# A change to a kernel

A Trainium2 kernel in Tile for eight cores. Each change is traced through the code before it is run; then its result is given, and at the end why.

## The inputs

From the reference program:

~~~python
kernel_name = 'mk_macaron_d1_jaxref_r4_4761e6'
_drawn_inputs = setup_float32
def setup_float32(seed: int=0):
    np.random.seed(seed)
    _w = jnp.asarray
    def _L0_attn_setup():
        import jax, jax.numpy as jnp
        import numpy as np
        H = 256
        B_SZ = 4
        L = 512
        key = jax.random.key(0)
        ks = jax.random.split(key, 7)
        s_in = 1.0 / np.sqrt(H)
        x = jax.random.normal(ks[0], (B_SZ, L, H), dtype=jnp.float32)
        W_proj = jax.random.uniform(ks[1], (4 * H, H), minval=-s_in, maxval=s_in, dtype=jnp.float32)
        W_delta = jax.random.uniform(ks[2], (H, H), minval=-s_in, maxval=s_in, dtype=jnp.float32)
        b_delta = jax.random.uniform(ks[3], (H,), minval=-s_in, maxval=s_in, dtype=jnp.float32)
        A = 0.02 * jax.random.normal(ks[4], (1, 1, H), dtype=jnp.float32)
        Bp = 0.02 * jax.random.normal(ks[5], (1, H, 1), dtype=jnp.float32)
        D = jnp.ones((1,), dtype=jnp.float32)
        return {'x': x, 'W_proj': W_proj, 'A': A, 'Bp': Bp, 'D': D, 'W_delta': W_delta, 'b_delta': b_delta}
    _L0_attn_in = _L0_attn_setup()
    def _L0_ffn_setup():
        import math
        import jax, jax.numpy as jnp
        import numpy as np
        CAPACITY_FACTOR = 1.25
        key = jax.random.key(0)
        ks = jax.random.split(key, 5)
        B, S, H, F, E = (4, 1024, 256, 256, 32)
        scale_in = 1.0 / math.sqrt(H)
        scale_mid = 1.0 / math.sqrt(F)
        return {'x': jax.random.normal(ks[0], (B, S, H), dtype=jnp.float32), 'w_router': jax.random.normal(ks[1], (H, E), dtype=jnp.float32) * scale_in, 'w_gate': jax.random.normal(ks[2], (E, H, F), dtype=jnp.float32) * scale_in, 'w_up': jax.random.normal(ks[3], (E, H, F), dtype=jnp.float32) * scale_in, 'w_down': jax.random.normal(ks[4], (E, F, H), dtype=jnp.float32) * scale_mid}
    _L0_ffn_in = _L0_ffn_setup()
    _d = {'L0_attn_x': _L0_attn_in['x'], 'L0_attn_W_proj': _L0_attn_in['W_proj'], 'L0_attn_A': _L0_attn_in['A'], 'L0_attn_Bp': _L0_attn_in['Bp'], 'L0_attn_D': _L0_attn_in['D'], 'L0_attn_W_delta': _L0_attn_in['W_delta'], 'L0_attn_b_delta': _L0_attn_in['b_delta'], 'L0_ffn_w_router': _L0_ffn_in['w_router'], 'L0_ffn_w_gate': _L0_ffn_in['w_gate'], 'L0_ffn_w_up': _L0_ffn_in['w_up'], 'L0_ffn_w_down': _L0_ffn_in['w_down']}
    _x0 = _d['L0_attn_x']
    _d['L0_attn_x'] = jax.random.normal(jax.random.fold_in(jax.random.key(0), 1), (8, 2048, 256), dtype=_x0.dtype)
    del _x0
    return _d
def setup_float32(seed=0):
    import zlib
    import numpy as np
    out = dict(_drawn_inputs(seed))
    spreads = {}
    factors = {}
    for name, (base, spread) in spreads.items():
        noise = np.random.default_rng([zlib.crc32(name.encode()), seed]).standard_normal(out[name].shape)
        drawn = base * np.exp(spread * noise) if base else spread * noise
        out[name] = jnp.asarray(drawn.astype(out[name].dtype))
    for name, factor in factors.items():
        out[name] = (out[name] * factor).astype(out[name].dtype)
    return out
def setup_inputs():
    return {k: jnp.asarray(v).astype(jnp.bfloat16) for k, v in setup_float32(0).items()}
~~~

## The kernel

This version passes the check below. Parts that the changes do not touch are left out, as marked.

~~~python
import contextlib
import numpy as np
from concourse import mybir, bass
from concourse.libnrt import (
    PhysicalAddress,
    get_dma_mask_from_physical,
    logical_to_physical_core_id,
)
dt = mybir.dt
AF = mybir.ActivationFunctionType
ALU = mybir.AluOpType
AX = mybir.AxisListType
P, H, E, NT, L = 128, 256, 32, 16, 2048
NG, GT = 4, 4
CAP = 640
OV = 15
MB = 48
FIRST = 16
CUT = CAP // P + 1
RW = H + 4
EPS = 1e-5
F32, BF, I32 = dt.float32, dt.bfloat16, dt.int32
ET = mybir.EngineType
def input_shard_spec():
    return {"L0_attn_x": (("core_a", "core_b", "hbm"), None, None)}
class K:
    pass
LNEXP = "natural_log_exp_and_others"
def load_consts(k):
    nc, cp = k.nc, k.cp
    ident = np.eye(P, dtype=np.float32)
    tri = np.triu(np.ones((P, P), np.float32), 1)
    rev = np.tile((E - np.arange(E)).astype(np.float32), (P, 1))
    pidx = np.arange(P, dtype=np.float32)[:, None]
    eio = np.tile(np.arange(E, dtype=np.float32), (P, 1))
    token = pidx + P * np.arange(NT, dtype=np.float32)
    spare = L + pidx + P * np.arange(MB, dtype=np.float32)
    packed = np.concatenate([ident, tri, rev, pidx, eio, token, spare], 1)
    c = nc.inline_tensor(np.ascontiguousarray(packed), "kconst")
    ct = cp.tile([P, packed.shape[1]], F32, name="ct")
    nc.scalar.dma_start(out=ct[:], in_=c[:, :])
    k.identf = ct[:, 0:P]
    k.rev = ct[:, 2 * P : 2 * P + E]
    k.pidx = ct[:, 2 * P + E : 2 * P + E + 1]
    q = 2 * P + E + 1
    k.eio = ct[:, q : q + E]
    k.token = ct[:, q + E : q + E + NT]
    k.spare = ct[:, q + E + NT : q + E + NT + MB]
    k.ident = cp.tile([P, P], BF, name="ident")
    nc.vector.tensor_copy(k.ident[:], ct[:, 0:P])
    k.tri = cp.tile([P, P], BF, name="tri")
    nc.vector.tensor_copy(k.tri[:], ct[:, P : 2 * P])
    k.ones = cp.tile([P, 512], BF, name="ones")
    nc.vector.memset(k.ones[:], 1.0)
    k.onesf = cp.tile([P, P], F32, name="onesf")
    nc.vector.memset(k.onesf[:], 1.0)
    k.zero = cp.tile([P, GT * E], BF, name="zero")
    nc.vector.memset(k.zero[:], 0.0)
    k.nhalf = cp.tile([P, GT], F32, name="nhalf")
    nc.vector.memset(k.nhalf[:], -0.5)
    k.ln2 = cp.tile([P, 1], F32, name="ln2")
    nc.vector.memset(k.ln2[:], float(np.log(2.0)))
    k.segs = cp.tile([P, E, 8], F32, name="segs")
    nc.vector.memset(k.segs[:], 1.0)
    nc.vector.memset(k.segs[:, :, 0:1], 0.0)
    k.eps = cp.tile([P, 1], F32, name="eps")
    nc.vector.memset(k.eps[:], EPS)
    before = np.zeros((8, P, 16), np.float32)
    for r in range(8):
        before[r, :, :r] = 1.0
        before[r, :, 8 + r] = 1.0
    btab = nc.inline_tensor(before, "kbefore")
    both = cp.tile([P, 16], F32, name="before")
    k.before, k.me = both[:, 0:8], both[:, 8:16]
    pid = nc.sync.partition_id()
    nc.sync.dma_start(
        out=both[:],
        in_=btab[bass.ds(pid, 1), :, :].rearrange("a p r -> (a p) r"),
    )
    wr = cp.tile([P, 2, E], BF, name="wr")
    nc.scalar.dma_start(
        out=wr[:], in_=k.ins["L0_ffn_w_router"].rearrange("(k p) e -> p k e", p=P)
    )
    k.wr = wr
def sp_dma(k, out, in_):
    d = k.nc.sync.dma_start(out=out, in_=in_)
    if k.sp_last is not None:
        after(k, d, k.sp_last)
    k.sp_last = d
def load_expert_weights(k, q, pairs=()):
    for e0 in pairs or (4 * q, 4 * q + 2):
        es = slice(e0, e0 + 2)
        for kk in range(2):
            rows = slice(kk * P, (kk + 1) * P)
            for s, name in ((2 * kk, "L0_ffn_w_gate"), (2 * kk + 1, "L0_ffn_w_up"), (4 + kk, "L0_ffn_w_down")):
                sp_dma(k, k.W[:, es, s, :], k.ins[name][es, rows, :].rearrange("e p f -> p e f"))
def load_blocks(k, f, q):
    xrows = f.xbuf[:, :].rearrange("(e r) h -> r e h", r=L)
    if q == 0:
        f.xbs = [k.sp.tile([P, 16, RW], BF, name=n) for n in ("xlT", "dl")]
    sp_dma(k, f.xbs[q // 4][:, 4 * (q % 4) : 4 * (q % 4) + 4, :].bitcast(I32), xrows[0:P, 4 * q : 4 * q + 4, :])
def after(k, inst, prev):
    k.tc.add_manual_dep(
        inst.ins,
        prev.ins.name,
        mybir.DependencyInfo(mybir.DependencyClass.NoSync, mybir.DependencyReason.DATA),
        reason="phase order",
    )
def layernorm_group(k, src, g, dst, f=None):
    nc, sp = k.nc, k.sp
    st = sp.tile([P, GT, 6], F32, name="ln_st")
    mv = sp.tile([P, GT, 2], F32, name="ln_mv")
    for j in range(GT):
        nc.vector.bn_stats(st[:, j, :], src[:, g * GT + j, :])
        k.aggr = nc.vector.bn_aggr(mv[:, j, :], st[:, j, :])
    rstd = sp.tile([P, GT], F32, name="ln_rstd")
    ve = sp.tile([P, GT], F32, name="ln_ve")
    if f is None:
        nc.vector.tensor_scalar(ve[:], mv[:, :, 1], EPS, None, ALU.add)
        k.pows.append(nc.gpsimd.tensor_tensor(rstd[:], ve[:], k.nhalf[:], ALU.pow))
    else:
        ln = nc.scalar.activation(ve[:], mv[:, :, 1], AF.Ln, bias=k.eps[:])
        if k.behind is not None:
            after(k, ln, k.behind)
        nc.scalar.activation(rstd[:], ve[:], AF.Exp, scale=-0.5)
    nb = sp.tile([P, GT], F32, name="ln_nb")
    nc.vector.scalar_tensor_tensor(nb[:], mv[:, :, 0], -1.0, rstd[:], ALU.mult, ALU.mult)
    for j in range(GT):
        fast = f is not None and f.i == 3 and g == NG - 1 and j == 1
        if not fast and (j % 2 or j and f is not None):
# ... lines 131 to 136 left out
            )
        else:
            (nc.gpsimd if j and g and f is None else nc.vector).tensor_scalar(
                dst[:, g * GT + j, 0:H],
                src[:, g * GT + j, :],
# ... lines 142 to 150 left out
def transpose_group(k, src, g, dst, halves=False):
    nc = k.nc
    tp = k.pp.tile([P, 2, GT, P], BF, name="pA")
# ... lines 154 to 157 left out
    if halves:
        for kk in range(2):
            nc.vector.tensor_copy(dst[:, kk, :], turned[:, kk, :])
        keep_warm(k, 4, "pD", last)
    else:
        k.turned = nc.scalar.copy(dst, turned)
def ffn_route_group(k, f, g):
    nc, sp = k.nc, k.sp
    xnT = sp.tile([P, 2, GT * P], BF, name="xnT")
# ... lines 167 to 169 left out
    lg = k.pp.tile([P, GT, E], F32, name="pB")
# ... lines 171 to 175 left out
    if f.i == 3 and g >= NG - 2:
        keep_warm(k, 5, "pD" if late else "pB", scored)
    ts = slice(g * GT, (g + 1) * GT)
    mx = sp.tile([P, GT], F32, name="mx")
    nc.vector.tensor_reduce(mx[:], lg[:], AX.X, ALU.max)
    ds = sp.tile([P, GT, E], F32, name="ds")
    nc.vector.tensor_tensor(ds[:], lg[:], mx[:].unsqueeze(2).to_broadcast([P, GT, E]), ALU.subtract)
    f.ds = ds
    sc = sp.tile([P, GT, E], F32, name="sc")
# ... lines 185 to 190 left out
    row = sp.tile([P, GT], F32, name="row")
    nc.vector.tensor_scalar(row[:], f.fi[:, ts], -float(L), float(E * L), ALU.mult, ALU.add)
    rk = k.pp.tile([P, GT, E], F32, name="pC")
# ... lines 194 to 227 left out
    rs = sp.tile([P, GT, E], F32, name="rs")
    nc.vector.tensor_tensor(rs[:], rk[:], oh[:, ts, :], ALU.mult)
    rank = sp.tile([P, GT], F32, name="rank")
    nc.vector.tensor_reduce(rank[:], rs[:], AX.X, ALU.add)
    f.routed = nc.vector.tensor_tensor(f.ri[:, ts], row[:], rank[:], ALU.add)
def ffn_gate_group(k, f, g):
    nc, sp = k.nc, k.sp
    t0, ts = g * GT, slice(g * GT, (g + 1) * GT)
    ex = sp.tile([P, GT, E], F32, name="ex")
    se = sp.tile([P, GT], F32, name="se")
# ... lines 238 to 242 left out
    for j in range(GT):
        sc_i = nc.gpsimd.indirect_dma_start(
            out=f.xbuf[:, :],
            out_offset=bass.IndirectOffsetOnAxis(ap=f.ri[:, t0 + j : t0 + j + 1], axis=0),
            in_=f.xn[:, t0 + j, :].bitcast(I32),
            in_offset=None,
        )
        unordered(k, sc_i, f"dispatch{f.i}")
def unordered(k, inst, key):
    k.tc.declare_no_dep(inst.ins, group=key, reason="each token has a row of its own")
    k.tc.add_to_no_dep_group(key, inst.ins)
def every_counts(k, f):
    if not hasattr(f, "every"):
        f.every = k.sp.tile([P, 8, len(f.parts), E], F32, name=f"every{f.i}")
    return f.every[:]
def ffn_counts(k, f):
    nc, sp = k.nc, k.sp
    n = len(f.parts)
    f.cnt = sp.tile([P, 3, E], F32, name=f"cnt{f.i}")
    cps = k.pp.tile([P, n, E], F32, name="pB")
# ... lines 263 to 270 left out
    else:
# ... lines 272 to 274 left out
        f.cnt2 = sp.tile([P, E], F32, name="cnt2")
        nc.vector.tensor_scalar(f.cnt2[:], f.cnt[:, 0, :], float(P - 1), None, ALU.add)
    every_counts(k, f)
def ffn_exchange(k, f, cc):
    inc = cc.remote_dma_broadcast_einops(
        f.every[:], f.sent, remote_sem=cc.sems[0], repeat="R p n e -> S p R n e"
    )
    cc.wait_inc(cc.sems[0], inc, acquire=[f.every[:]])
def ffn_accept(k, f):
    nc, sp = k.nc, k.sp
    tot = f.every[:, :, 0, :]
    prv = sp.tile([P, 8, E], F32, name="prv")
    nc.vector.tensor_tensor(prv[:], tot, k.before.unsqueeze(2).to_broadcast([P, 8, E]), ALU.mult)
    prior = sp.tile([P, E], F32, name="prior")
    nc.vector.tensor_reduce(prior[:], prv[:].rearrange("p r e -> p e r"), AX.X, ALU.add)
    room = sp.tile([P, E], F32, name="room")
    nc.vector.tensor_scalar(room[:], prior[:], -1.0, float(CAP), ALU.mult, ALU.add)
    f.na = sp.tile([P, E], F32, name=f"na{f.i}")
    if not f.skip:
        room2 = sp.tile([P, E], F32, name="room2")
        nc.vector.tensor_scalar(room2[:], prior[:], -1.0, float(CAP + P - 1), ALU.mult, ALU.add)
        f.c1 = sp.tile([P, E], I32, name="c1")
        nc.vector.scalar_tensor_tensor(f.c1[:], room2[:], float(P - 1), f.cnt2[:], ALU.max, ALU.min)
    nc.vector.scalar_tensor_tensor(f.na[:], room[:], 0.0, f.cnt[:, 0, :], ALU.max, ALU.min)
def ffn_late(k, f):
    nc, sp = k.nc, k.sp
    tot = f.every[:, :, 0, :].rearrange("p r e -> p e r")
    second = f.every[:, :, 1, :].rearrange("p r e -> p e r")
    upto = sp.tile([P, E, 8], F32, name="upto")
    after(k, nc.vector.tensor_copy(upto[:], tot), f.mapped)
    nc.vector.tensor_tensor_scan(
        upto[:].rearrange("p e r -> p (e r)"),
        k.segs[:].rearrange("p e r -> p (e r)"),
        upto[:].rearrange("p e r -> p (e r)"),
        0.0,
        ALU.mult,
        ALU.add,
    )
    room = sp.tile([P, E, 8], F32, name="prv")
    nc.vector.tensor_tensor(room[:], second, upto[:], ALU.subtract)
    nc.vector.tensor_scalar(room[:], room[:], float(CAP), 0.0, ALU.add, ALU.max)
    nc.vector.tensor_tensor(room[:], room[:], second, ALU.min)
    f.late = sp.tile([P, 8], I32, name="late")
    nc.vector.tensor_reduce(f.late[:], room[:].rearrange("p e r -> p r e"), AX.X, ALU.max)
    f.mylate = sp.tile([P, 1], I32, name="mylate")
    junk = sp.tile([P, 8], F32, name="junk8")
    nc.vector.tensor_tensor(junk[:], f.late[:], k.me, ALU.mult)
    nc.vector.tensor_reduce(f.mylate[:], junk[:], AX.X, ALU.max)
def ffn_map(k, f, na):
    nc, sp = k.nc, k.sp
    V, NB = E, f.most
    if f.skip:
        f.c1 = sp.tile([P, V], I32, name="c1")
        nc.vector.tensor_scalar(f.c1[:], na, 127.0, None, ALU.add)
    c1 = f.c1
    c2 = sp.tile([P, V], I32, name="c2")
    nc.vector.tensor_scalar(c2[:], c1[:], 7, None, ALU.arith_shift_right)
    if f.skip:
        nb = sp.tile([P, V], F32, name="nb")
        nc.vector.tensor_scalar(nb[:], c2[:], -float(f.skip), 0.0, ALU.add, ALU.max)
    else:
        nb = c2
    cum = sp.tile([P, V], F32, name="cum")
    nc.vector.tensor_tensor_scan(cum[:], k.ones[:, 0:V], nb[:], 0.0, ALU.mult, ALU.add)
    f.tot = sp.tile([P, 1], I32, name=f"tot{f.i}")
    nc.vector.tensor_copy(f.tot[:], cum[:, V - 1 : V])
    def col(name):
        return sp.tile([P, 1], F32, name=name)
    done, eo, bo, no = sp.tile([P, V], F32, name="done"), col(f"eo{f.i}"), col("bo"), col("no")
    nc.vector.scalar_tensor_tensor(done[:], cum[:], k.pidx, k.ones[:, 0:V], ALU.is_le, ALU.mult, accum_out=eo[:])
    dm = sp.tile([P, V], F32, name="dm")
    nc.vector.scalar_tensor_tensor(dm[:], done[:], float(P), nb[:], ALU.mult, ALU.mult, accum_out=bo[:])
    dn = sp.tile([P, V], F32, name="dn")
# ... lines 348 to 352 left out
    dc, co = sp.tile([P, V], F32, name="dc"), col("co")
# ... lines 354 to 356 left out
    vals = sp.tile([P, 4], F32, name="vals")
# ... lines 358 to 364 left out
    f.oe = sp.tile([P, NB], I32, name=f"oe{f.i}")
    nc.vector.tensor_copy(f.oe[:], mp[:, 0, :])
    f.from_ = sp.tile([P, NB], I32, name=f"from{f.i}")
    nc.vector.tensor_copy(f.from_[:], mp[:, 1, :])
    f.orow = sp.tile([P, NB], I32, name=f"orow{f.i}")
    nc.vector.tensor_scalar(f.orow[:], mp[:, 1, :], k.pidx, None, ALU.add)
    fresh = sp.tile([P, NB], F32, name="fresh")
    nc.vector.tensor_scalar(fresh[:], mp[:, 2, :], k.pidx, None, ALU.is_le)
    f.live = sp.tile([P, NB], F32, name=f"live{f.i}")
    nc.vector.scalar_tensor_tensor(f.live[:], mp[:, 3, :], k.pidx, fresh[:], ALU.is_gt, ALU.mult)
    f.dead = sp.tile([P, NB], F32, name=f"dead{f.i}")
# ... lines 376 to 379 left out
def spread(k, f, vals, n, bank):
    nc, NB = k.nc, f.most
    dgv = k.sp.tile([P, n, NB], F32, name="dgv")
# ... lines 383 to 388 left out
    mp = k.pp.tile([P, n, NB], F32, name=bank)
# ... lines 390 to 397 left out
def accept_blocks(k, f):
    nc, sp = k.nc, k.sp
    dn = sp.tile([P, E], F32, name="dn")
    no = sp.tile([P, 1], F32, name="no")
    nc.vector.scalar_tensor_tensor(
        dn[:], k.eio[:, 0:E], f.eo[:], f.na[:], ALU.is_equal, ALU.mult, accum_out=no[:]
    )
    va = sp.tile([P, 1], F32, name="va")
    nc.vector.tensor_tensor(va[:], no[:], f.so[:], ALU.subtract)
    mp = spread(k, f, va[:], 1, "pB")
    f.good = sp.tile([P, f.most], F32, name="good")
    nc.vector.tensor_scalar(f.good[:], mp[:, 0, :], k.pidx, None, ALU.is_gt)
def static_rows(k, f, q=None):
    nc, sp = k.nc, k.sp
    if q is None:
        cnt, na = f.cnt[:, 0, :], f.na[:]
        f.slive = sp.tile([P, E], F32, name="slive")
        nc.vector.tensor_scalar(f.slive[:], cnt, k.pidx, None, ALU.is_gt)
        f.sdead = sp.tile([P, E], F32, name="sdead")
        nc.vector.scalar_tensor_tensor(f.sdead[:], cnt, k.pidx, k.spare[:, 0:E], ALU.is_le, ALU.mult)
        f.sgood = sp.tile([P, E], F32, name="sgood")
# ... lines 419 to 421 left out
    xb = f.xbs[q // 4]
    ids = xb[:, ms, H : H + 2].bitcast(I32).rearrange("p e o -> p (e o)")
    gate = xb[:, ms, H + 2 : H + 4].bitcast(F32).rearrange("p e o -> p (e o)")
    if q == 0:
        f.sr, f.si, f.sg = (sp.tile([P, E], d, name=n) for d, n in ((F32, "srow"), (I32, "sidx"), (F32, "sgate")))
    row, si, sg = (v[:, es] for v in (f.sr, f.si, f.sg))
    first = nc.vector.tensor_tensor(row, ids, f.slive[:, es], ALU.mult)
    if q:
        after(k, first, f.last_h)
    nc.vector.tensor_tensor(si, row, f.sdead[:, es], ALU.add)
    last = nc.vector.tensor_tensor(sg, f.sgood[:, es], gate, ALU.mult)
    if q:
        after(k, last, f.last_h)
    return si, sg
def ffn_experts(k, f):
    nc, sp, W = k.nc, k.sp, k.W
    yos = [sp.tile([P, 16, H], BF, name=n) for n in ("cs", "xl")]
    for q in range(8):
        xb = f.xbs[q // 4][:, 4 * (q % 4) : 4 * (q % 4) + 4, :]
        yo = yos[q // 4][:, 4 * (q % 4) : 4 * (q % 4) + 4, :]
        si_, sg_ = static_rows(k, f, q)
        for hf in range(2):
            e0 = 4 * q + 2 * hf
            tp = k.pp.tile([P, 2, 2, P], BF, name="pA")
            for b in range(2):
                for kk in range(2):
                    nc.tensor.transpose(tp[:, kk, b, :], xb[:, 2 * hf + b, kk * P : (kk + 1) * P], k.ident[:])
            xT = sp.tile([P, 2, 2, P], BF, name="xT")
            nc.vector.tensor_copy(xT[:], tp[:])
            gp = k.pp.tile([P, 2, 2, P], F32, name="pB")
            up = k.pp.tile([P, 2, 2, P], F32, name="pC")
            for dst, s in ((gp, 0), (up, 1)):
                for b in range(2):
                    for j in range(2):
                        for kk in range(2):
                            nc.tensor.matmul(
                                dst[:, b, j, :],
                                lhsT=W[:, e0 + b, 2 * kk + s, j * P : (j + 1) * P],
                                rhs=xT[:, kk, b, :],
                                start=kk == 0,
                                stop=kk == 1,
                            )
            si = sp.tile([P, 2, 2, P], BF, name="si")
            nc.scalar.activation(si[:], gp[:], AF.Silu)
            hT = sp.tile([P, 2, 2, P], BF, name="hT")
            ev = nc.vector.tensor_tensor(hT[:], up[:], si[:], ALU.mult)
            yp = k.pp.tile([P, 2, H], F32, name="pD")
            for b in range(2):
                for j in range(2):
                    f.last_mm = nc.tensor.matmul(
                        yp[:, b, :], lhsT=hT[:, b, j, :], rhs=W[:, e0 + b, 4 + j, :], start=j == 0, stop=j == 1
                    )
            for b in range(2):
                f.last_y = nc.scalar.activation(yo[:, 2 * hf + b, :], yp[:, b, :], AF.Copy, scale=sg_[:, 2 * hf + b : 2 * hf + b + 1])
                put = nc.gpsimd.indirect_dma_start(
                    out=f.ybuf[:, :],
                    out_offset=bass.IndirectOffsetOnAxis(ap=si_[:, 2 * hf + b : 2 * hf + b + 1], axis=0),
                    in_=yo[:, 2 * hf + b, :],
                    in_offset=None,
                )
                unordered(k, put, f"combine{f.i}")
            f.last_h = ev
            t = e0 // 2
            bs = nc.vector.tensor_scalar(
                f.base[:, t, :], f.src[:, t, :], f.hs[:, t : t + 1], f.hb[:, t : t + 1], ALU.mult, ALU.add
            )
            after(k, bs, ev)
def ffn_blocks(k, f, sizes, units=()):
    n = f.n
    def rest(i):
        if i < len(sizes):
            with k.tc.If(n > sizes[i - 1]):
                if f.skip and i == 1:
                    ffn_accept(k, f)
                    accept_blocks(k, f)
                if i - 1 < len(units):
                    list(units[i - 1].run())
                else:
                    list(Blocks(k, f, range(sizes[i - 1], sizes[i])).run())
                rest(i + 1)
    rest(1)
def wide(f, o):
    return not f.skip
class Blocks:
    def __init__(self, k, f, todo):
        self.k, self.f, self.todo = k, f, list(todo)
        self.ev, self.xb, self.xT, self.hh, self.to = {}, {}, {}, {}, {}
        self.at, self.begun, self.last = {}, 0, {}
        self.group, self.hT, self.yp = {}, {}, {}
        if not f.skip:
            self.rows = self.numbers(f.from_, ET.SP, E * L - P)
    def numbers(self, tab, engine, top):
        for q in range(0, len(self.todo), 8):
            part = self.todo[q : q + 8]
            if engine == ET.SP and part[0] == 0:
                part = part[1::2]
            step = part[1] - part[0] if len(part) > 1 else 1
            _, regs = self.k.nc.values_load_multi_w_load_instructions(
                tab[0:1, part[0] : part[-1] + 1 : step], engines=[engine], min_val=0, max_val=top
            )
            yield from zip(part, regs)
    def begin(self, n):
        for o in self.todo[self.begun : n]:
            self.head(o)
        self.begun = max(n, self.begun)
    def head(self, o):
        k, f = self.k, self.f
        nc, sp, W = k.nc, k.sp, k.W
        if wide(f, o):
            if o % FIRST == 0:
                f.early = sp.tile([P, FIRST, RW], BF, name="dl")
                f.yos = sp.tile([P, FIRST, H], BF, name="cs")
                f.tos = sp.tile([P, FIRST], I32, name="tos")
            if o % 4 == 0:
                self.group[o] = f.early[:, o % FIRST : o % FIRST + 4, :]
        else:
            self.group[o] = k.yg.tile([P, 1, RW], BF, name="yg")[:]
        self.xb[o] = self.group[o][:, 0, :] if f.skip else self.group[o - o % 4][:, o % 4, :]
        if not f.skip and (o >= 8 or o % 2):
            while o not in self.at:
                n, row = next(self.rows)
                self.at[n] = row
            nc.sync.dma_start(out=self.xb[o].bitcast(I32), in_=f.xbuf[bass.ds(self.at[o], P), :])
        else:
            self.pool_head = nc.gpsimd.indirect_dma_start(
                out=self.xb[o].bitcast(I32),
                out_offset=None,
                in_=f.xbuf[:, :],
                in_offset=bass.IndirectOffsetOnAxis(ap=f.orow[:, o : o + 1], axis=0),
            )
    def first(self, o):
        k, f = self.k, self.f
        nc, sp, W = k.nc, k.sp, k.W
        tp = k.pp.tile([P, 2, P], BF, name="pA")
        for kk in range(2):
            self.keep("pe", nc.tensor.transpose(tp[:, kk, :], self.xb[o][:, kk * P : (kk + 1) * P], k.ident[:]))
        self.xT[o] = sp.tile([P, 2, P], BF, name="xT")
        self.keep("dve", nc.vector.tensor_copy(self.xT[o][:], tp[:]))
        if f.skip or o % 4 == 0:
            n = 1 if f.skip else 4
            os = slice(o, o + n)
            tos = (f.tos[:, o % FIRST : o % FIRST + 4] if wide(f, o) else k.yo4.tile([P, n], I32, name="to")[:])
            row = k.sp.tile([P, n], F32, name="trow")
            ids = self.group[o][:, :, H : H + 2].bitcast(I32).rearrange("p o i -> p (o i)")
            self.keep("dve", nc.vector.tensor_tensor(row[:], ids, f.live[:, os], ALU.mult))
            self.keep("dve", nc.vector.tensor_tensor(tos, row[:], f.dead[:, os], ALU.add))
            for i in range(n):
                self.to[o + i] = tos[:, i : i + 1]
    def second(self, o):
        k, f = self.k, self.f
        nc, sp, W = k.nc, k.sp, k.W
        gu = k.pp.tile([P, 2, H], F32, name="pB")
        for kk in range(2):
            mm = nc.tensor.matmul(
                gu[:],
                lhsT=self.xT[o][:, kk, :],
                rhs=W[:, bass.ds(self.ev[o], 1), 2 * kk : 2 * kk + 2, :].rearrange("p a c f -> p (a c) f"),
                start=kk == 0,
                stop=kk == 1,
            )
            self.keep("pe", mm)
        si = sp.tile([P, H], BF, name="si")
        self.keep("act", nc.scalar.activation(si[:], gu[:, 0, :], AF.Silu))
        self.hh[o] = sp.tile([P, H], BF, name="hho")
        self.keep("dve", nc.vector.tensor_tensor(self.hh[o][:], gu[:, 1, :], si[:], ALU.mult))
    def third(self, o):
        k, f = self.k, self.f
        nc, sp, W = k.nc, k.sp, k.W
        tp2 = k.pp.tile([P, 2, P], BF, name="pC")
        for kk in range(2):
            self.keep("pe", nc.tensor.transpose(tp2[:, kk, :], self.hh[o][:, kk * P : (kk + 1) * P], k.ident[:]))
        self.hT[o] = sp.tile([P, 2, P], BF, name="hT")
        self.keep("act", nc.scalar.copy(self.hT[o][:], tp2[:]))
    def fourth(self, o):
        k, f = self.k, self.f
        nc, sp, W = k.nc, k.sp, k.W
        yp = k.pp.tile([P, H], F32, name="pD")
        for j in range(2):
            mm = nc.tensor.matmul(
                yp[:],
                lhsT=self.hT[o][:, j, :],
                rhs=W[:, bass.ds(self.ev[o], 1), 4 + j, :].rearrange("p a f -> p (a f)"),
                start=j == 0,
                stop=j == 1,
            )
            self.keep("pe", mm)
        self.yp[o] = yp
    def fifth(self, o):
        k, f = self.k, self.f
        nc, sp, W = k.nc, k.sp, k.W
        yp = self.yp[o]
        yo = f.yos[:, o % FIRST, :] if wide(f, o) else k.yo4.tile([P, H], BF, name="yo4")[:]
        gate = self.xb[o][:, H + 2 : H + 4].bitcast(F32)
        if f.skip:
            nc.vector.tensor_scalar(yo, yp[:], gate, f.good[:, o : o + 1], ALU.mult, ALU.mult)
        else:
            if o % 2:
                self.keep("dve", nc.vector.tensor_scalar(yo, yp[:], gate, None, ALU.mult))
            else:
                self.keep("act", nc.scalar.activation(yo, yp[:], AF.Copy, scale=gate))
        kw = {} if f.skip else {"compute_op": ALU.add}
        f.put = put = nc.gpsimd.indirect_dma_start(
            out=f.ybuf[:, :],
            out_offset=bass.IndirectOffsetOnAxis(ap=self.to[o], axis=0),
            in_=yo,
            in_offset=None,
            **kw,
        )
        unordered(k, put, f"combine{f.i}")
    def run(self):
        f, todo = self.f, self.todo
        m, ahead = len(todo), 6 if f.skip else 8
        self.ev.update(self.numbers(f.oe, ET.PE, E - 1))
        self.begin(min(ahead, m))
        for i in range(m + 4):
            if 0 <= i - 4 < m:
                self.fourth(todo[i - 4])
            if 0 <= i - 3 < m:
                self.third(todo[i - 3])
            if 0 <= i - 4 < m:
                self.fifth(todo[i - 4])
            if i < m:
                self.first(todo[i])
            if 0 <= i - 1 < m:
                self.second(todo[i - 1])
            self.begin(min(i + 1 + ahead, m))
            yield i
    def keep(self, engine, inst):
        if not self.f.skip:
            if engine in self.last:
                after(self.k, inst, self.last[engine])
            self.last[engine] = inst
def load_group(k, f, g):
    if g == 0:
        f.yg = k.sp.tile([P, NT, H], BF, name="xn")
    rows = slice(g * GT * P, (g + 1) * GT * P)
    k.nc.sync.dma_start(out=f.yg[:, g * GT : (g + 1) * GT, :], in_=f.ybuf[rows, :].rearrange("(t p) h -> p t h", p=P))
def ffn_combine_group(k, f, g):
    for eng, t0 in ((k.nc.vector, g * GT), (k.nc.gpsimd, g * GT + 2)):
        ts = slice(t0, t0 + 2)
        add = eng.tensor_tensor(k.res[:, ts, :], f.yg[:, ts, :], f.base[:, ts, :], ALU.add)
        if g > 1 and eng is k.nc.gpsimd:
            after(k, add, k.pows[g - 2])
        if g and eng is k.nc.vector:
            after(k, add, k.aggr)
def attn_weights(k, f):
    nc, sp, cp, ins = k.nc, k.sp, k.cp, k.ins
    wp = ins["L0_attn_W_proj"]
    wall = sp.tile([P, 6, H], BF, name="cs")
    for i, r0 in enumerate((0, 512, 768)):
        nc.gpsimd.dma_start(
            out=wall[:, 2 * i : 2 * i + 2, :], in_=wp[r0 : r0 + H, :].rearrange("(c p) h -> p c h", p=P)
        )
    wd = sp.tile([P, 2, H], BF, name="dl")
    nc.gpsimd.dma_start(out=wd[:], in_=ins["L0_attn_W_delta"].rearrange("(c p) h -> p c h", p=P))
    vecs = sp.tile([P, 3, 2], BF, name="vecs")
    with nc.allow_non_contiguous_dma(reason="256-element vectors"):
        nc.gpsimd.dma_start(out=vecs[:, 0, :], in_=ins["L0_attn_A"].rearrange("a b (c p) -> p (a b c)", p=P))
        nc.gpsimd.dma_start(out=vecs[:, 1, :], in_=ins["L0_attn_Bp"].rearrange("a (c p) b -> p (a b c)", p=P))
        nc.gpsimd.dma_start(out=vecs[:, 2, :], in_=ins["L0_attn_b_delta"].rearrange("(c p) -> p c", p=P))
        dv = sp.tile([P, 1], BF, name="dv")
        nc.gpsimd.dma_start(out=dv[:], in_=ins["L0_attn_D"][:].unsqueeze(0).to_broadcast([P, 1]))
    k.vec = cp.tile([P, 3, 2], F32, name="vec")
    after(k, nc.vector.tensor_copy(k.vec[:], vecs[:]), f.routed)
    dvf = sp.tile([P, 1], F32, name="dvf")
    after(k, nc.vector.tensor_copy(dvf[:], dv[:]), f.routed)
    def tr(src):
        tp = k.pp.tile([P, 2, H], BF, name="pA")
        for c in range(2):
            for kk in range(2):
                t = nc.tensor.transpose(tp[:, kk, c * P : (c + 1) * P], src[:, c, kk * P : (kk + 1) * P], k.ident[:])
                after(k, t, f.ranked)
        return tp
    tp = tr(wd)
    wdT = sp.tile([P, 2, H], BF, name="xlT")
    nc.vector.tensor_copy(wdT[:], tp[:])
    tp = tr(wall[:, 2:4, :])
    k.wcT = cp.tile([P, 2, H], BF, name="wcT")
    nc.vector.tensor_copy(k.wcT[:], tp[:])
    k.wc = cp.tile([P, 2, H], BF, name="wc")
    after(k, nc.vector.tensor_copy(k.wc[:], wall[:, 2:4, :]), f.routed)
    tp = tr(wall[:, 4:6, :])
    k.wrT = cp.tile([P, 2, H], BF, name="wrT")
    nc.vector.tensor_scalar(k.wrT[:], tp[:], dvf[:], None, ALU.mult)
    wf = k.pp.tile([P, 2, H], F32, name="pB")
    for kk in range(2):
        for m in range(2):
            nc.tensor.matmul(
                wf[:, kk, :], lhsT=wall[:, m, kk * P : (kk + 1) * P], rhs=wdT[:, m, :], start=m == 0, stop=m == 1
            )
    k.wfT = cp.tile([P, 2, H], BF, name="wfT")
    nc.vector.tensor_copy(k.wfT[:], wf[:])
def attn_front_group(k, a, g):
    nc, sp = k.nc, k.sp
    layernorm_group(k, k.res, g, a.xl)
    transpose_group(k, a.xl, g, a.xlT[:, :, g * 512 : (g + 1) * 512])
    for c in range(2):
        z = k.pp.tile([P, 512], F32, name="pB")
# ... lines 720 to 727 left out
        part = sp.tile([P, 1], F32, name="dsum")
        a.softplus = nc.scalar.activation(
            a.dl[:, c, g * 512 : (g + 1) * 512],
            z[:],
            AF.Softplus,
# ... lines 733 to 735 left out
        a.before[g, c] = a.last[c]
        if g == 0:
            a.last[c] = part[:]
        else:
            tot = sp.tile([P, 1], F32, name="dtot")
# ... lines 741 to 752 left out
def attn_scan(k, a, g, c):
    scan = k.nc.vector.tensor_tensor_scan(
        a.cs[:, c, g * 512 : (g + 1) * 512],
        k.ones[:, 0:512],
        a.dl[:, c, g * 512 : (g + 1) * 512],
        0.0 if g == 0 else a.before[g, c],
        ALU.mult,
        ALU.add,
    )
    after(k, scan, k.aggr)
def attn_middle(k, a):
    nc, sp = k.nc, k.sp
    a.ex = sp.tile([P, 2, L], BF, name="x")
    pre = nc.scalar.preload_act_table_set(LNEXP)
    after(k, pre, a.softplus)
    for lo, hi in ((0, 512), (512, 1024), (1024, L)):
        for c in range(2):
            k.behind = nc.scalar.activation(
                a.ex[:, c, lo:hi], a.dl[:, c, lo:hi], AF.Exp, scale=k.vec[:, 0, c : c + 1]
            )
            after(k, k.behind, pre)
    s = sp.tile([P, 2], F32, name="ssum")
    uc = sp.tile([P, 2], F32, name="uc")
    junk = sp.tile([P, H], F32, name="prv")
# ... lines 777 to 782 left out
    sh = sp.tile([P, 2, 2], BF, name="sh")
    nc.vector.tensor_copy(sh[:, 0, :], s[:])
    nc.vector.tensor_tensor(sh[:, 1, :], s[:], sh[:, 0, :], ALU.subtract)
    cp_ = k.pp.tile([P, 2], F32, name="pD")
# ... lines 787 to 796 left out
    sc = sp.tile([P, 2, 2], F32, name="scal")
    nc.vector.tensor_tensor(sc[:, 0, :], uc[:], k.vec[:, 1, :], ALU.mult)
    nc.vector.tensor_tensor(sc[:, 1, :], cp_[:], k.vec[:, 1, :], ALU.mult)
    a.dg = sp.tile([P, 2, 2, P], BF, name="dg")
# ... lines 801 to 805 left out
def attn_out_tile(k, a, t):
    nc = k.nc
    o = k.pp.tile([P, H], F32, name="pD")
    cols = slice(t * P, (t + 1) * P)
    nc.tensor.matmul(o[:], lhsT=a.xlT[:, 0, cols], rhs=k.wrT[:, 0, :], start=True, stop=False)
    for c in range(2):
        hc = slice(c * P, (c + 1) * P)
        for w, src in enumerate((a.ex, a.cs)):
            nc.tensor.matmul(
                o[:, hc], lhsT=src[:, c, cols], rhs=a.dg[:, w, c, :], start=False, stop=False, skip_group_check=True
# ... lines 816 to 820 left out
def send(k, cc, pieces, announce=True):
    tc = k.tc
    for arm in tc.SwitchCoreId([ET.Pool], n=256):
# ... lines 824 to 827 left out
        for src, dst, s0 in pieces:
            if me == 0:
                for r in range(1, 8) if announce else ():
                    cc.wait_inc(cc.sems[s0 + r], popcount(masks[r]), acquire=[dst(r)])
            else:
                pa = PhysicalAddress.from_phys(phys[0])
                cc.remote_dma(
# ... lines 835 to 841 left out
def keep_warm(k, n, bank="pC", prev=None):
    junk = k.pp.tile([P, 512], F32, name=bank)
    for _ in range(n):
        mm = k.nc.tensor.matmul(junk[:], lhsT=k.ones[:, 0:P], rhs=k.ones[:], start=True, stop=True)
        if prev is not None:
            after(k, mm, prev)
        prev = mm
def links(r):
    phys = [logical_to_physical_core_id(i, 0, trn_type="TRN2") for i in (0, r)]
    return popcount(get_dma_mask_from_physical(phys[1], phys[0]))
def popcount(m):
    return bin(m).count("1")
def make_ffn(k, i, skip, src, base, cuts, ybuf):
    f = K()
    nc, sp = k.nc, k.sp
    f.i, f.skip, f.src, f.base = i, skip, src, base
    f.xn = sp.tile([P, NT, RW], BF, name="xn")
    nc.vector.tensor_copy(f.xn[:, :, H : H + 2].bitcast(I32), k.token.unsqueeze(2))
    f.oh = sp.tile([P, NT, E], BF, name="oh")
    f.fi = sp.tile([P, NT], F32, name="fi")
    f.ri = sp.tile([P, NT], I32, name=f"ri{i}")
    f.hs = sp.tile([P, NT], F32, name="hs")
    f.hb = sp.tile([P, NT], F32, name="hb")
    f.xbuf, f.ybuf = k.xbuf, ybuf
    f.first_row = sp.tile([P, 1], F32, name="first_row")
    nc.vector.tensor_scalar(f.first_row[:], k.pidx, float(P), float(P * skip), ALU.mult, ALU.add)
    f.parts = []
    for t0, t1 in zip(cuts, cuts[1:]):
        p = K()
        p.t0, p.t1 = t0, t1
        f.parts.append(p)
    f.most = OV if skip else MB
    f.s0 = E * skip
    return f
def kernel(tc, ins, outs):
# ... lines 877 to 880 left out
    with (
# ... lines 882 to 884 left out
        tc.sbuf_pool(name="gathered", bufs=8) as yg,
        tc.sbuf_pool(name="results", bufs=8) as yo4,
        tc.tile_pool(name="psum", bufs=2, space=bass.MemoryType.PSUM) as pp,
    ):
        class SP:
            rot = {
                "xb", "yo", "xT", "si", "hT", "xbo", "xTo", "sio", "hho", "hTo", "yoo", "yg",
                "ds", "ex", "se", "rank", "ln_st", "ln_nb", "ln_hs", "ln_hb", "ln_mv", "ln_ve", "ln_rstd", "mx", "sc", "rs", "row", "ri",
            }
            seen = 0
            def tile(self, shape, dtype, name):
                if name in ("dsum", "dtot"):
                    SP.seen += 1
                    name = f"{name}{SP.seen}"
                return (sp2 if name in self.rot else sp1).tile(shape, dtype, name=name)
        k.cp, k.sp, k.pp, k.yg, k.yo4 = cp, SP(), pp, yg, yo4
        k.sp_last = None
        x = sp1.tile([P, NT, H], BF, name="x")
# ... lines 903 to 905 left out
        k.xbuf = nc.dram_tensor("xbuf", [E * L, RW // 2], I32)
        ybuf = nc.dram_tensor("ybuf", [L + MB * P, H], BF)
        obuf = nc.dram_tensor("obuf", [L + MB * P, H], BF)
        nc.scalar.preload_act_table_set(LNEXP)
        load_consts(k)
        zt = sp1.tile([P, 8, RW], BF, name="xl")
        nc.vector.memset(zt[:], 0.0)
        for q in range(4):
            sp_dma(k, k.xbuf[:, :].rearrange("(e r) h -> r e h", r=L)[0:P, 8 * q : 8 * q + 8, :], zt[:].bitcast(I32))
        keep_warm(k, 20, "pB")
        k.W = cp.tile([P, E, 6, H], BF, name="W")
        k.res = sp1.tile([P, NT, H], F32, name="res")
# ... lines 918 to 938 left out
        ffn_counts(k, f1)
        with tc.collective(replica_groups=[list(range(8))], shared_outs=[f1.every[:]], sems=1) as cc:
            ffn_exchange(k, f1, cc)
        ffn_map(k, f1, f1.cnt[:, 0, :])
        keep_warm(k, 11, "pB", f1.spread)
        f1.n = nc.values_load(f1.tot[0:1, 0:1], min_val=0, max_val=OV)
        ffn_blocks(k, f1, (0, 4, OV))
        ffn_accept(k, f1)
        static_rows(k, f1)
        ffn_experts(k, f1)
        keep_warm(k, 26, "pB", f1.last_mm)
        pre = nc.scalar.preload_act_table_set("softplus")
        after(k, pre, f1.last_y)
        a = K()
        a.xl = sp1.tile([P, NT, H + 2], BF, name="xl")
        nc.vector.memset(a.xl[:, :, H : H + 2], 1.0)
        a.xlT = sp1.tile([P, 2, L], BF, name="xlT")
        a.dl = sp1.tile([P, 2, L], BF, name="dl")
        a.cs = sp1.tile([P, 2, L], BF, name="cs")
        a.last, a.before = [None, None], {}
        a.G = [k.pp.tile([P, 512], F32, name="pC") for _ in range(2)]
        for g in range(NG):
            load_group(k, f1, g)
        for g in range(NG):
            ffn_combine_group(k, f1, g)
            attn_front_group(k, a, g)
        for g in range(NG - 1):
            for c in range(2):
                attn_scan(k, a, g, c)
        attn_middle(k, a)
        f3 = make_ffn(k, 3, 0, k.res, k.res, (0, CUT, NT), obuf)
        ot = sp1.tile([P, NT, H], BF, name="xl")
        first = nc.dram_tensor("first", [8, CUT * P, H], BF)
        again = nc.dram_tensor("again", [8, (NT - CUT) * P, H], BF)
        plain = [
            (t0, t1, nc.dram_tensor(f"plain{t0}", [8, P, t1 - t0, H], BF), s0)
            for t0, t1, s0 in ((CUT, 2 * GT, 0), (2 * GT, 3 * GT, 7), (3 * GT, NT, 14))
        ]
        pid = nc.partition_id()
        def send_plain(i):
            t0, t1, d, s0 = plain[i]
            send(k, cc, [(ot[:, t0:t1, :], lambda r: d[r], s0)])
        def put_plain(i, eng):
            t0, t1, d, s0 = plain[i]
            for r in range(8):
                eng.dma_start(
                    out=out[r, t0 * P : t1 * P, :].rearrange("(t p) h -> p t h", p=P),
                    in_=d[r] if r else ot[:, t0:t1, :],
                )
        def base_group(g):
            for t in range(g * GT, (g + 1) * GT):
                if g >= NG - 2 and t % 2:
                    bs = nc.scalar.activation(
                        ot[:, t, :],
                        f3.src[:, t, :],
                        AF.Identity,
                        bias=f3.hb[:, t : t + 1],
                        scale=f3.hs[:, t : t + 1],
                    )
                    after(k, bs, f3.gated)
                else:
                    bs = (nc.vector if g >= NG - 2 else nc.gpsimd).tensor_scalar(
                        ot[:, t, :], f3.src[:, t, :], f3.hs[:, t : t + 1], f3.hb[:, t : t + 1], ALU.mult, ALU.add
                    )
                    if g >= NG - 2:
                        after(k, bs, f3.routed)
            nc.sync.dma_start(
                out=obuf[g * GT * P : (g + 1) * GT * P, :].rearrange("(t p) h -> p t h", p=P),
                in_=ot[:, g * GT : (g + 1) * GT, :],
            )
        shared = [first, again] + [p[2] for p in plain]
        with tc.collective(
            replica_groups=[list(range(8))],
            shared_outs=[every_counts(k, f3)] + [p[tuple(slice(None) for _ in p.shape)] for p in shared],
            sems=43,
        ) as cc:
            for g in range(NG):
                for j in range(GT):
                    attn_out_tile(k, a, g * GT + j)
                layernorm_group(k, k.res, g, f3.xn, f3)
                if g:
                    ffn_gate_group(k, f3, g - 1)
                    base_group(g - 1)
                    if g == 2:
                        send_plain(0)
                ffn_route_group(k, f3, g)
            ffn_counts(k, f3)
            ffn_gate_group(k, f3, NG - 1)
            base_group(NG - 1)
            with tc.If(pid == 0):
                put_plain(0, nc.sync)
            ffn_exchange(k, f3, cc)
            def is_first(prev):
                nz = sp1.tile([P, 1], I32, name=f"nz{prev.ins.name}")
                cp = nc.vector.tensor_copy(nz[:], k.before[:, 0:1])
                after(k, cp, prev)
                return nz, nc.values_load(nz[0:1, 0:1], engines=[ET.SP, ET.Activation], min_val=0, max_val=1)
            keep_warm(k, 22, prev=f3.counted)
            ffn_accept(k, f3)
            ffn_map(k, f3, f3.na[:])
            keep_warm(k, 18, prev=f3.spread)
            ffn_late(k, f3)
            unit = Blocks(k, f3, range(FIRST))
            unit.begin(FIRST)
            cell = ot[0:1, 2 * GT, 0:1]
            after(k, nc.gpsimd.tensor_copy(cell, cell), unit.pool_head)
            send_plain(1)
            f3.n = nc.values_load(f3.tot[0:1, 0:1], min_val=0, max_val=MB)
            for i in unit.run():
                if i == 2:
                    nz, rank = is_first(unit.last["dve"])
                    seen, cell = sp1.tile([1, 1], I32, name="seen"), ot[0:1, NT - 1, 0:1]
                    read = nc.gpsimd.tensor_copy(seen[:], nz[0:1, :])
                    after(k, nc.gpsimd.tensor_copy(cell, cell), read)
                    send_plain(2)
            with tc.If(rank == 0):
                put_plain(1, nc.sync)
                put_plain(2, nc.sync)
            ffn_blocks(k, f3, (FIRST, 32, MB))
            hi = slice(CUT * P, L)
            halves = [slice(0, CUT // 2 * P), slice(CUT // 2 * P, CUT * P)]
            def flat(v):
                return v.rearrange("(p t) h -> p (t h)", p=P)
            send(
                k,
                cc,
                [
                    (flat(obuf[lo, :]), lambda r, lo=lo: flat(first[r, lo, :]), s0)
                    for lo, s0 in zip(halves, (21, 28))
                ],
            )
            mine = nc.values_load(f3.mylate[0:1, 0:1], engines=[ET.Pool], min_val=0, max_val=L)
            with tc.If(mine > 0):
                send(k, cc, [(flat(obuf[hi, :]), lambda r: flat(again[r]), 35)], False)
            with tc.If(pid == 0):
                for lo in halves:
                    for i, r in enumerate((3, 0, 1, 2, 5, 4, 7, 6)):
                        (nc.scalar, nc.sync)[i % 2].dma_start(out=out[r, lo, :], in_=first[r, lo, :] if r else obuf[lo, :])
                loads, late = nc.values_load_multi_w_load_instructions(
                    f3.late[0:1, 0:8], engines=[ET.Pool], min_val=0, max_val=L
                )
                for r in range(8):
                    with tc.If(late[r] > 0):
                        if r:
                            cc.wait_inc(cc.sems[35 + r], links(r), acquire=[flat(again[r])])
                        nc.gpsimd.dma_start(out=out[r, hi, :], in_=again[r] if r else obuf[hi, :])
~~~

## The check

Each version is built for the chip and then run in the instruction-level simulator with its race detector on. The run must end, and the outputs must be finite and agree with the reference within bounds. A version can fail by a data race, a semaphore race, a deadlock, NaN or inf, wrong values, a read of memory that it has not written, or a refusal by the build. The simulator fills memory that was never written with NaN and refuses most reads of bytes that still belong to an earlier tile. Tile gives a tile its slot at its first write; tiles of one tag take their slots in the order in which the code first writes them, while other ready work may be reordered; a deadlock over slots is found when the kernel is built.

## Change 1, to the kernel above

~~~diff
--- before.py
+++ after.py
@@ -15,7 +15,8 @@
 CAP = 640
 OV = 15
 MB = 48
-FIRST = 16
+FIRST = 12
+WIDE = 16
 CUT = CAP // P + 1
 RW = H + 4
 EPS = 1e-5
@@ -528,12 +529,12 @@
         k, f = self.k, self.f
         nc, sp, W = k.nc, k.sp, k.W
         if wide(f, o):
-            if o % FIRST == 0:
-                f.early = sp.tile([P, FIRST, RW], BF, name="dl")
-                f.yos = sp.tile([P, FIRST, H], BF, name="cs")
-                f.tos = sp.tile([P, FIRST], I32, name="tos")
+            if o % WIDE == 0:
+                f.early = sp.tile([P, WIDE, RW], BF, name="dl")
+                f.yos = sp.tile([P, WIDE, H], BF, name="cs")
+                f.tos = sp.tile([P, WIDE], I32, name="tos")
             if o % 4 == 0:
-                self.group[o] = f.early[:, o % FIRST : o % FIRST + 4, :]
+                self.group[o] = f.early[:, o % WIDE : o % WIDE + 4, :]
         else:
             self.group[o] = k.yg.tile([P, 1, RW], BF, name="yg")[:]
         self.xb[o] = self.group[o][:, 0, :] if f.skip else self.group[o - o % 4][:, o % 4, :]
@@ -560,7 +561,7 @@
         if f.skip or o % 4 == 0:
             n = 1 if f.skip else 4
             os = slice(o, o + n)
-            tos = (f.tos[:, o % FIRST : o % FIRST + 4] if wide(f, o) else k.yo4.tile([P, n], I32, name="to")[:])
+            tos = (f.tos[:, o % WIDE : o % WIDE + 4] if wide(f, o) else k.yo4.tile([P, n], I32, name="to")[:])
             row = k.sp.tile([P, n], F32, name="trow")
             ids = self.group[o][:, :, H : H + 2].bitcast(I32).rearrange("p o i -> p (o i)")
             self.keep("dve", nc.vector.tensor_tensor(row[:], ids, f.live[:, os], ALU.mult))
@@ -610,7 +611,7 @@
         k, f = self.k, self.f
         nc, sp, W = k.nc, k.sp, k.W
         yp = self.yp[o]
-        yo = f.yos[:, o % FIRST, :] if wide(f, o) else k.yo4.tile([P, H], BF, name="yo4")[:]
+        yo = f.yos[:, o % WIDE, :] if wide(f, o) else k.yo4.tile([P, H], BF, name="yo4")[:]
         gate = self.xb[o][:, H + 2 : H + 4].bitcast(F32)
         if f.skip:
             nc.vector.tensor_scalar(yo, yp[:], gate, f.good[:, o : o + 1], ALU.mult, ALU.mult)
@@ -1040,6 +1041,8 @@
             ffn_late(k, f3)
             unit = Blocks(k, f3, range(FIRST))
             unit.begin(FIRST)
+            more = Blocks(k, f3, range(FIRST, WIDE))
+            more.begin(WIDE - FIRST)
             cell = ot[0:1, 2 * GT, 0:1]
             after(k, nc.gpsimd.tensor_copy(cell, cell), unit.pool_head)
             send_plain(1)
@@ -1054,7 +1057,8 @@
             with tc.If(rank == 0):
                 put_plain(1, nc.sync)
                 put_plain(2, nc.sync)
-            ffn_blocks(k, f3, (FIRST, 32, MB))
+            ffn_blocks(k, f3, (FIRST, WIDE), [more])
+            ffn_blocks(k, f3, (WIDE, 32, MB))
             hi = slice(CUT * P, L)
             halves = [slice(0, CUT // 2 * P), slice(CUT // 2 * P, CUT * P)]
             def flat(v):
~~~

### Trace

1. The hunks in order.
 - Constants: `FIRST` goes from 16 to 12 and `WIDE = 16` is new.
 - `head`: the tiles `dl` [128,16,260] BF, `cs` [128,16,256] BF and `tos` [128,16] I32 are sized and indexed by `WIDE`. Their shapes stay as they were.
 - `first`: the slice of `f.tos` goes by `o % WIDE`.
 - `fifth`: the slice of `f.yos` goes by `o % WIDE`.
 - Kernel body: after `unit.begin(FIRST)`, a second object `more = Blocks(k, f3, range(12, 16))` is made and `more.begin(4)` is called.
 - Tail: `ffn_blocks(k, f3, (12, 16), [more])` runs first, then `ffn_blocks(k, f3, (16, 32, 48))`.

2. Space. The per-partition bytes are 16·260·2 = 8320 for `dl`, 16·256·2 = 8192 for `cs` and 64 for `tos`, the same as with `FIRST` = 16. No new tile name appears, so there is no growth.

3. Heads of `unit`. `begin(12)` calls `head(0)` to `head(11)`. At o=0, `o % WIDE == 0` makes the three tiles. At o=0, 4 and 8, `self.group[o]` gets columns 0:4, 4:8 and 8:12. Blocks 0, 2, 4 and 6 go through the Pool gather; blocks 1, 3, 5, 7 and 8 to 11 go through SP. In `numbers`, the first part is [0..7], cut by `part[1::2]` to [1,3,5,7] with step 2. The second part is [8..11], four registers. The generator therefore yields 1,3,5,7,8,9,10,11, exactly what `while o not in self.at` asks for.

4. Heads of `more`. Does it have an `early` tile? For o=12, `12 % 16` is not 0, so no tile is made, and `f.early` is the one that `unit` made, since it lives on `f`. `12 % 4 == 0` sets `more.group[12]` to columns 12:16. For o=13, 14 and 15, `self.group[o - o % 4]` is `more.group[12]`, present in this object's own dict. All four take the SP path because `o >= 8`. `more.rows` has one part [12,13,14,15]; `part[0]` is 12, so the odd cut does not apply; step is 1 and the slice is `tab[0:1, 12:16:1]`. The columns were written by `nc.vector.tensor_copy(f.from_[:], mp[:, 1, :])` over all NB = 48 columns.

5. SP registers. Formerly the parts were 4 and 8; now they are 4, 4 and 4, so the row values still total 12. On PE, `unit.run` loads 8 + 4 instead of 8 + 8 before the later Ifs, and `more.run` loads 4 more inside its If: the same 16. The count does not rise.

6. `unit.pool_head`. Could the new heads displace it? `more` holds no Pool gather and is another object, so `unit.pool_head` is still that of o=6. The edge before `send_plain(1)` keeps its meaning.

7. `unit.run` with m=12. `self.begin(min(8, 12))` finds `begun` = 12 and the slice is empty; `max` keeps 12. i runs 0 to 15. At i=0 `first(0)` writes `f.tos[:,0:4]`; at i=2 `unit.last["dve"]` exists from `first(0)`; at i=4 `fourth(0)` and `fifth(0)` run; at i=8 `first(8)` writes `tos` 8:12; at i=15 `fifth(11)` writes `yos` column 11. The hook `if i == 2` is reached once. So `nz` and `rank` are defined before the If that uses them.

8. `ffn_blocks(k, f3, (12, 16), [more])`. `rest(1)`: 1 < 2, so `tc.If(n > 12)`. `f.skip` is 0, so no acceptance is done. `0 < len(units)` leads to `list(units[0].run())`, the `more` object. `rest(2)` finds 2 < 2 false and ends. Inside, `begin(min(8, 4))` is empty since `begun` is 4. `ev` gets keys 12 to 15 from `f.oe` on PE. i=0: `first(12)` reads `xb[12]`, then builds `tos` columns 12:16 with `live[:, 12:16]` and `dead[:, 12:16]`; i=7: `fifth(15)` uses `yos` column 15 and `to[15]`. Each key read was set by this object.

9. The second call, `(16, 32, 48)`. `If(n > 16)` runs `Blocks(range(16, 32))`; its `head(16)` makes fresh `dl`, `cs` and `tos`, and `ev` covers 16 to 31. `If(n > 32)` nests inside with 32 to 47. Could a block be dropped or done twice? The ranges 0:12, 12:16, 16:32 and 32:48 tile 0:48. n is `f.tot`, the last entry of `cum`, the number of blocks. A skipped block has index at least n and holds no token of its own. For n=14, blocks 14 and 15 run with `live` zero and spare rows from `dead`, as blocks past n did before. For n=12 the four skipped blocks carry nothing. The omitted part of `ffn_map` hides how `mp` is built, but its meaning per column does not change.

10. Is `early` reused too soon? The columns 12:16 are filled outside the If and read inside `If(n > 12)`. The new `dl` tile is first written at `head(16)`, in a later If. Tile's release depends on all accessors, including the reads by PE, DVE and ACT in the first If and the SP loads before it. The next write comes after these in code order, so no slot cycle arises. `f.yos` and `f.tos` get their slots in `unit.run`, outside any If, before `more` writes into other columns of them. Their last readers are the scatters of `more`, which the release also covers.

11. Unwritten reads. If n ≤ 12, `yos` 12:16 and `tos` 12:16 stay unwritten; their only readers are `first` and `fifth` of blocks 12 to 15, in the same untaken If. `early` 12:16 is loaded always, from rows clamped to `E * L - P`, by the same kind of load that ran unconditionally for these blocks before. Nothing reads bytes left blank.

12. Accumulating scatters. The Trainium skill's DMA page warns that another write landing between an accumulate's read and its write is lost. Are the scatters of `more` beside others on the same rows? `unordered` removes only the order within `combine3`; each token has one row, and dead lanes go to `f.dead` rows, per block column from `spare`. Moving four scatters into an If changes no address. `base_group` writes `obuf` by ordinary tracked DMAs, and the later `send` reads `obuf` outside the Ifs through tracked accesses.

13. Chains and neighbours. `more.last` starts empty, so its `keep` edges stay inside its own If; none points at an instruction of a later scope. The new SP loads sit where loads 12 to 15 already sat, ahead of `send_plain(1)`. The If with `put_plain` now comes between load and use; it touches `ot`, `out` and `plain`, not `dl`. Collective semaphores and their counts are untouched.

14. Weighing. No fault was found in indices, tiles, conditions or registers. The riskiest new access is the read of `f.early[:, 12:16, :]` inside `If(n > 12)` of data loaded before it, with the slot taken again by `head(16)`. It is closed by `more.begin(WIDE - FIRST)` writing all four columns unconditionally and by the release depending on every accessor. The forecast is a pass, with a remainder for how the builder carries a tile across two sibling Ifs.

Verdict before the run: it passes the check (chance of passing: 83 in 100).

### Result

The version passed the check.

## Why change 1 passed

A near version deadlocked:

~~~text
concourse.bass_interp.DeadlockException: Deadlock detected!
Tile dl_5398 (needed by I-5251, BassTileConditionalBlock from kernel.py::494) is waiting for a slot of tag 'dl' (without tag= or offset=, a tile's tag is its name) of pool 'work' (bufs=1); all of that tag's slots are held by dl_3623.
If the tiles on a line above must be live at the same time, raise bufs= for their tag or give some of them another tag.
Core 0 deadlocked waiting for tile slot dl_5398 (space=SB, bytes=1064960, tag=Some("dl_work_98")) in instruction I-5251
~~~

From that version to this one:

~~~diff
--- before.py
+++ after.py
@@ -1058,5 +1058,6 @@
                 put_plain(1, nc.sync)
                 put_plain(2, nc.sync)
-            ffn_blocks(k, f3, (FIRST, WIDE, 32, MB), [more])
+            ffn_blocks(k, f3, (FIRST, WIDE), [more])
+            ffn_blocks(k, f3, (WIDE, 32, MB))
             hi = slice(CUT * P, L)
             halves = [slice(0, CUT // 2 * P), slice(CUT // 2 * P, CUT * P)]
~~~

The place most likely to break is the single slot of tag `dl`. `f.early` gets its slot at `unit.begin(FIRST)`, outside any If, and its columns 12:16 are last read by `more` inside `If(n > 12)`. `head(16)` needs a new `dl`.

What keeps it right is the split into two calls: `ffn_blocks(k, f3, (FIRST, WIDE), [more])`, then `ffn_blocks(k, f3, (WIDE, 32, MB))`. The Ifs are siblings. The first ends with the old tile's last reads, the slot is released, and the second then takes it.

The near version passed `(FIRST, WIDE, 32, MB), [more]` to one call, so `rest` nested `If(n > 16)` inside `If(n > 12)`. Tile schedules an If as one unit. The nested `If(n > 16)` needed the new tile (likely `dl_5398`, for I-5251, a `BassTileConditionalBlock`) before it could be placed, while the old one (likely `dl_3623`) could be released only after the `If(n > 12)` around it. The message gives `bufs=1` and 1064960 bytes, which is 128 · 16 · 260 · 2.

The rule comes from the message together with Tile's treatment of Ifs. `If(n > 32)` nested in `If(n > 16)` is harmless: the tile it replaces is both taken and last read inside that outer unit.

On a chip. No chip run of this version is shown, and a pass in the simulator leaves that open.

The trace in hindsight. The forecast was right. Step 10 decided it: the new `dl` is first written in "a later If", after the old tile's last accessors. It argued from code order and did not say that an If is placed whole, which is why sibling and nested Ifs differ. The counts recompute: SP parts of 4, 4 and 4; PE loads 8 + 4 and 4; i runs 0 to 15 and, for `more`, 0 to 7; the ranges tile 0:48. One detail is false: step 11 counts `first` among the readers of `yos` and `tos`, but `first` only writes `tos`, and both are read by the scatter in `fifth`; its conclusion stands. Step 11's "clamped" is not shown either: the code passes `E * L - P` as `max_val`, and nothing printed says that this clamps the value. Steps 9 and 12 rest on the left-out lines of `ffn_map` for `live` and `dead`. The result settles step 14's doubt about a tile carried across two sibling Ifs.

To carry over. When an If uses a tile that got its slot before the If, check that no new tile of that `bufs=1` tag is first written inside the same If, nested Ifs included; put the new tile in a later sibling If.
